# A change to a kernel

A Trainium2 kernel in raw Bass. Each change is traced through the code before it is run; then its result is given, and at the end why.

## The inputs

From the reference program:

~~~python
kernel_name = 'mk_gnn_preln_d2_gnn_r64_96c50f'
~~~

The reference program's inputs, by name, type and shape:

~~~text
x: float32 [50000, 128]
src: int32 [12500]
dst: int32 [12500]
edge_attr_128: float32 [12500, 128]
edge_weight1: float32 [12500, 1]
L0_gnn_W_in: float32 [128, 128]
L0_gnn_b_in: float32 [128]
L0_gnn_Wq: float32 [2, 128, 128]
L0_gnn_bq: float32 [2, 128]
L0_gnn_Wk: float32 [2, 128, 128]
L0_gnn_bk: float32 [2, 128]
L0_gnn_Wv: float32 [2, 128, 128]
L0_gnn_bv: float32 [2, 128]
L0_gnn_We: float32 [2, 1, 128]
L0_gnn_Wskip: float32 [2, 128, 128]
L0_gnn_bskip: float32 [2, 128]
L0_gnn_Wbeta: float32 [2, 384, 1]
L0_gnn_bn_gamma: float32 [2, 128]
L0_gnn_bn_beta: float32 [2, 128]
L1_gnn_u: float32 [64, 128]
L1_gnn_W1a: float32 [256, 256]
L1_gnn_b1a: float32 [256]
L1_gnn_W1b: float32 [256, 128]
L1_gnn_b1b: float32 [128]
L1_gnn_W2a: float32 [384, 256]
L1_gnn_b2a: float32 [256]
L1_gnn_W2b: float32 [256, 128]
L1_gnn_b2b: float32 [128]
~~~

## The kernel

This version passes the check below. Parts that the changes do not touch are left out, as marked.

~~~python
from collections import namedtuple
from contextlib import ExitStack, contextmanager
import concourse.bass as bass
from concourse import mybir
ALU = mybir.AluOpType
ACT = mybir.ActivationFunctionType
F32 = mybir.dt.float32
I32 = mybir.dt.int32
NODES, EDGES, D, HEADS, LAYERS = 50000, 12500, 128, 4, 2
HD = D // HEADS
TILE, TILES = 125, 4
CH = TILE * TILES
NCHUNK, ECHUNK = NODES // CH, EDGES // CH
SPLIT = 112
EPS = 1e-5
BIG = 1.0e37
MAPW = 16
NOWHERE = 1 << 20
AHEAD = 16
def Group(**named):
    return namedtuple("Group", named)(**named)
def made(k):
    return k + AHEAD + 1
def pipeline(eng, n, unroll, stages, peel=0):
    head = max(lag for lag, _ in stages) + peel
    turns = (n - head) // unroll
# ... lines 27 to 30 left out
    for t in range(head):
        peeled(t)
    with eng.Fori(0, turns) as i:
        for s in range(unroll):
            for lag, stage in stages:
                d = head + s - lag
                stage(unroll * i + d, d % unroll, i + d // unroll)
# ... lines 38 to 44 stand in the diff
        if at:
            begin.append((sems[-1], at))
        return sems[-1]
    def start(eng):
        for s, at in begin:
            eng.sem_inc(s, at)
    with ExitStack() as ctx:
        yield Group(
            sb=lambda n, s, d=F32: ctx.enter_context(nc.sbuf_tensor(f"{name}_{n}", s, d)),
            ps=lambda n, s=(128, 512): ctx.enter_context(nc.psum_tensor(f"{name}_{n}", list(s), F32)),
            stage=lambda n: sem(n, AHEAD),
            count=lambda n: sem(n),
            loaded=lambda n, u: [sem(f"{n}{s}") for s in range(u)],
# ... lines 58 to 64 stand in the diff
    sp.sem_inc(seen, 1)
def rows_of(table, row0):
    return table[bass.ds(row0, CH), :].rearrange("(p j) f -> p (j f)", j=TILES)
# ... lines 68 to 80 left out
def tile_cols(t, j, ordered):
    return t[:, j:CH:TILES] if ordered else t[:, j * TILE:(j + 1) * TILE]
def by_tile(ps):
# ... lines 84 to 93 stand in the diff
        gate_cols = ph.sb("gate_cols", [128, LAYERS, 2])
        ucol = ph.sb("ucol", [128, 1])
        b2a = ph.sb("b2a", [128, 2])
        w2u = ph.sb("w2u", [128, 256])
        ones = ph.sb("ones", [128, D])
        dsti = ph.sb("dsti", [TILE, ECHUNK, TILES], I32)
# ... lines 100 to 109 stand in the diff
        @block.sync
        def _(sp):
            def load(dst, src):
                sp.dma_start(dst, src).then_inc(loaded, 16)
# ... lines 114 to 167 stand in the diff
            pool.memset(w.blocks[:], 0.0).then_inc(ones_made, 1)
            pool.memset(w.power[:], -0.5).then_inc(ones_made, 1)
            pool.memset(w.eps[:], EPS).then_inc(ones_made, 1)
            pool.memset(w.two[:], 2.0).then_inc(ones_made, 1)
# ... lines 172 to 177 stand in the diff
            def after(ins):
                nonlocal n
                n += 1
                ins.then_inc(dve_made, 1)
                dve.wait_ge(dve_made, n)
            dve.wait_ge(loaded, all_loaded)
# ... lines 184 to 187 left out
            for l in range(LAYERS):
                after(dve.tensor_tensor(gate_cols[:, l, 0:1], beta3[:, l, 0:1], beta3[:, l, 2:3], ALU.add))
                after(dve.tensor_tensor(gate_cols[:, l, 1:2], beta3[:, l, 1:2], beta3[:, l, 2:3], ALU.subtract))
                after(dve.tensor_scalar(w.gate_out[:, l], ones[:], gate_cols[:, l, 0:1], None, ALU.mult))
                after(dve.tensor_scalar(gate_x[:, l], ones[:], gate_cols[:, l, 1:2], None, ALU.mult))
            dve.wait_ge(pe_made, 1)
            after(dve.tensor_copy(wskipT[:].rearrange("p l f -> p (l f)"), ps[:, 0:LAYERS * D]))
            dve.wait_ge(pe_made, 2)
            after(dve.tensor_copy(w.gate_h[:].rearrange("p l f -> p (l f)"), psg[:, 0:LAYERS * D]))
# ... lines 197 to 202 stand in the diff
            after(dve.tensor_scalar(endi[:].rearrange("p c j -> p (c j)"), f2[:], float(NOWHERE), None, ALU.add))
            dve.sem_inc(dve_made, 99 - n)
        @block.tensor
        def _(pe):
            pe.wait_ge(loaded, all_loaded)
            pe.wait_ge(ones_made, 8)
            for l in range(LAYERS):
                last = pe.transpose(ps[:, l * D:(l + 1) * D], w.Wskip[:, l], w.ident[:])
            last.then_inc(pe_made, 1)
            pe.wait_ge(dve_made, 4 * LAYERS + 1)
            for l in range(LAYERS):
                pe.matmul(psg[:, l * D:(l + 1) * D], wskipT[:, l], gate_x[:, l], start=True, stop=True)
                pe.matmul(psg[:, LAYERS * D + l:LAYERS * D + l + 1], gate_x[:, l], w.bskip[:, l:l + 1], start=True, stop=True)
            for h in range(2):
                last = pe.matmul(psg[:, 300 + h:301 + h], w2u[:, h * 128:(h + 1) * 128], ucol[:], start=True, stop=True)
            last.then_inc(pe_made, 1)
# ... lines 219 to 235 left out
        last = pe.transpose(ps[:, j * TILE:(j + 1) * TILE], rows[:, j], ident[0:TILE, 0:TILE])
    last.then_inc(sem, 1)
def to_rows(pe, ps, t, ident, ordered, sem):
# ... lines 239 to 248 stand in the diff
        st = ph.sb("st", [TILE, 2, TILES, 6])
        mv = ph.sb("mv", [TILE, U, TILES, 2])
        ve, rstd, nb = (ph.sb(n, [TILE, U, TILES]) for n in ("ve", "rstd", "nb"))
        h0, sig = ph.sb("h0", [128, 2, CH]), ph.sb("sig", [128, 2, CH])
        h1, y = ph.sb("h1", [128, U, CH]), ph.sb("y", [128, U, CH])
        win = ph.sb("win", [128, CH + 2], I32)
        cont, ywn = ph.sb("cont", [128, CH]), ph.sb("ywn", [128, CH])
        psT, psW, psX, psZ = ([ph.ps(f"{n}{s}") for s in range(2)] for n in ("psT", "psW", "psX", "psZ"))
        x_loaded = ph.loaded("x_loaded", U)
        index_loaded, win_loaded = ph.loaded("index_loaded", 2), ph.count("win_loaded")
# ... lines 259 to 261 left out
        m = Group(**{n: ph.stage(n + "_made") for n in names.split()})
# ... lines 263 to 265 left out
        def kept(q, r, back=0):
            q -= back
            if q < 0:
                q, r = q + U, r - 1
            return made(5 * r + min(q, DST))
        with nc.Block() as block:
            @block.sync
            def _(sp):
                ph.start(sp)
                def load(k, q, r):
                    if q < DST:
                        hold(sp, ph.seen, m.xn, made(k - U))
                        move_rows(sp, flat(x, q), rows_of(a["x"], chunk(q, r)), x_loaded[q])
                def load_index(end, r):
                    if not (isinstance(r, int) and r == 0):
                        hold(sp, ph.seen, x_loaded[DST + end], x_full(DST) * r)
                    sp.dma_start(index[:, end], index_slot(a["src" if end else "dst"], r * CH)).then_inc(index_loaded[end], 16)
                def load_dst(k, q, r):
                    if q == 0:
                        load_index(0, r)
# ... lines 286 to 289 left out
                    if q == DST:
                        hold(sp, ph.seen, x_loaded[q], x_full(q) * (r + 1))
                        move_rows(sp, rows_of(scratch.xd, r * CH), flat(x, q), xd_stored)
# ... lines 293 to 298 stand in the diff
                    hold(sp, ph.seen, m.h1, made(k))
                    sp.dma_start(cols_of(table, chunk(q, r)), h1[:, q]).then_inc(h1_stored[q], 16)
                def store_y(k, q, r):
                    if q != SRC:
                        hold(sp, ph.seen, m.y, kept(q, r))
# ... lines 304 to 309 stand in the diff
                    if q != SRC:
                        sp.wait_ge(y_stored[q], 16 + 16 * (chunks // U))
            @block.gpsimd
            def _(pool):
                def fetch(k, q, r):
# ... lines 315 to 323 left out
                    for j in (2 * half, 2 * half + 1):
                        pool.indirect_dma_start(x[:, to, j], None, a["x"], bass.IndirectOffsetOnAxis(index[:, end, j:j + 1], 0),
                                                bounds_check=NODES - 1, oob_is_err=False).then_inc(x_loaded[to], 16)
# ... lines 327 to 334 left out
            def _(dve):
# ... lines 336 to 347 left out
                def make_h1(k, q, r):
                    dve.wait_ge(m.w_in, made(k))
                    if q != SRC:
                        dve.wait_ge(m.xz, kept(q, r, U))
                    dve.wait_ge(h1_stored[q], 16 * r + 16)
                    dve.tensor_scalar(h1[:, q], psW[q % 2][:, 0:CH], w.b_in[:, 0:1], 0.0, ALU.add, ALU.max).then_inc(m.h1, 1)
                def make_y(k, q, r):
                    if q == SRC:
                        return
                    dve.wait_ge(m.sig, kept(q, r))
                    dve.wait_ge(m.ystats, kept(q, r, U))
                    dve.wait_ge(y_stored[q], 16 * r + 16)
                    dve.scalar_tensor_tensor(out=y[:, q], in0=psX[q % 2][:, 0:CH], scalar=w.bskip[:, 0:1],
                                             in1=sig[:, q % 2], op0=ALU.add, op1=ALU.mult).then_inc(m.y, 1)
                def ystats(k, q, r):
                    if q == SRC:
                        return
                    if q < DST:
                        dve.wait_ge(m.y, kept(q, r))
# ... lines 367 to 372 left out
                    dve.wait_ge(m.y, kept(q, r))
                    dve.wait_ge(m.ystats, kept(q, r, 1))
# ... lines 375 to 379 left out
            def _(pe):
# ... lines 381 to 384 left out
                def first(k, q, r):
# ... lines 386 to 388 left out
                def skip(k, q, r):
# ... lines 390 to 392 left out
                    pe.wait_ge(m.y, kept(q, r, 2))
                    pe.matmul(psZ[q % 2][:, 0:CH], w.gate_h[:, 0], h1[:, q], start=True, stop=True)
                    pe.matmul(psX[q % 2][:, 0:CH], w.Wskip[:, 0], h1[:, q], start=True, stop=True).then_inc(m.xz, 1)
                pipeline(pe, chunks, U, [(5, turn), (7, first), (9, skip)])
            @block.scalar
            def _(act):
# ... lines 399 to 409 left out
                def make_sig(k, q, r):
                    if q == SRC:
                        return
                    act.wait_ge(m.xz, kept(q, r))
                    act.wait_ge(m.y, kept(q, r, 2))
                    act.activation(sig[:, q % 2], psZ[q % 2][:, 0:CH], ACT.Sigmoid, bias=w.gate_b[:, 0:1]).then_inc(m.sig, 1)
                pipeline(act, chunks, U, [(6, make_h0), (4, make_xn), (10, make_sig)])
def batch_norm_params(nc, w, l):
    with phase(nc, f"bn{l}") as ph, nc.Block() as block:
        done, pool_done = ph.count("dve_done"), ph.count("pool_done")
# ... lines 420 to 423 left out
        ratio = EDGES / NODES
        @block.vector
        def _(dve):
# ... lines 427 to 449 left out
        def _(pool):
            pool.wait_ge(done, 12)
            pool.tensor_tensor(rs[:, 1:2], rs[:, 0:1], w.power[:, 0:1], ALU.pow).then_inc(pool_done, 1)
def dense_second(nc, a, w, scratch):
    U = 8
    with phase(nc, "second") as ph:
# ... lines 456 to 467 left out
        src, src_row = ph.sb("src", [TILE, NCHUNK], I32), ph.sb("src_row", [TILE, NCHUNK], I32)
# ... lines 469 to 471 left out
        with nc.Block() as block:
            @block.sync
            def _(sp):
                ph.start(sp)
                sp.dma_start(src[:], a["src"].rearrange("(p t) -> p t", t=NCHUNK)).then_inc(src_loaded, 16)
                def load(t, q, r):
                    hold(sp, ph.seen, m.bn, made(2 * t + 1 - U))
                    sp.dma_start(pair_cols(yin, q), cols_of(scratch.yT, t * 2 * CH, 2 * CH)).then_inc(y_loaded[q], 16)
                    hold(sp, ph.seen, m.h2, made(2 * t + 1 - U))
                    sp.dma_start(pair_cols(hin, q), cols_of(scratch.hT, t * 2 * CH, 2 * CH)).then_inc(h_loaded[q], 16)
                def store_rows(t, q, r):
                    hold(sp, ph.seen, m.rows, made(2 * t + 1))
                    dst = pair_rows(scratch.h2, t * 2 * CH)
                    sp.dma_start(dst[0:SPLIT], pair(rows, q)[0:SPLIT]).then_inc(rows_stored[q], 16)
                    sp.dma_start(dst[SPLIT:TILE], pair(rows, q)[SPLIT:TILE]).then_inc(rows_stored2[q], 16)
# ... lines 487 to 493 left out
                for sems in (rows_stored, rows_stored2, y_stored):
                    for q in range(U // 2):
                        sp.wait_ge(sems[q], 16 + 16 * len(range(q, NCHUNK // 2, U // 2)))
            @block.scalar
            def _(act):
                def bn(k, q, r):
                    act.wait_ge(y_loaded[q // 2], 16 * r + 16)
                    act.wait_ge(m.h2, made(k - 2))
                    act.activation(act1[:, q % 2], yin[:, q], ACT.Relu, bias=w.bn[:, 1:2], scale=w.bn[:, 0:1]).then_inc(m.bn, 1)
                def make_rows(k, q, r):
                    act.wait_ge(m.turned, made(k))
                    act.wait_ge(rows_stored[q // 2], 16 * r + 16)
                    act.wait_ge(rows_stored2[q // 2], 16 * r + 16)
                    act.copy(flat(rows, q), psR[q % 2][0:TILE]).then_inc(m.rows, 1)
                def make_sig(k, q, r):
                    act.wait_ge(m.xz, made(k))
                    act.wait_ge(m.y, made(k - 2))
                    act.activation(sig[:, q % 2], psZ[q % 2][:, 0:CH], ACT.Sigmoid, bias=w.gate_b[:, 1:2]).then_inc(m.sig, 1)
                pipeline(act, NCHUNK, U, [(3, make_sig), (0, bn), (3, make_rows)])
            @block.gpsimd
            def _(pool):
                def look_up(k, q, r):
                    pool.wait_ge(m.si, made(k))
                    pool.wait_ge(m.row, made(k - U))
                    pool.sem_inc(ph.seen, 1)
                    pool.indirect_dma_start(entry[:, q], None, scratch.node_map, bass.IndirectOffsetOnAxis(si[:, q], 0),
                                            bounds_check=NODES - 1, oob_is_err=False).then_inc(looked_up[q], 16)
                pipeline(pool, NCHUNK, U, [(0, look_up)])
            @block.vector
            def _(dve):
                def take_index(k, q, r):
                    dve.wait_ge(m.row, made(k - U))
                    dve.tensor_copy(si[:, q], src[:, bass.ds(k, 1)]).then_inc(m.si, 1)
# ... lines 527 to 546 left out
            def _(pe):
                def turn(k, q, r):
                    pe.wait_ge(m.rows, made(k - 2))
                    to_rows(pe, psR[q % 2], h2[:, q], w.ident, False, m.turned)
                def skip(k, q, r):
                    pe.wait_ge(m.h2, made(k))
                    pe.wait_ge(m.y, made(k - 2))
                    pe.matmul(psZ[q % 2][:, 0:CH], w.gate_h[:, 1], h2[:, q], start=True, stop=True)
                    pe.matmul(psX[q % 2][:, 0:CH], w.Wskip[:, 1], h2[:, q], start=True, stop=True).then_inc(m.xz, 1)
                pipeline(pe, NCHUNK, U, [(2, skip), (2, turn)])
def dense_last(nc, a, w, scratch, out):
    U = 8
    with phase(nc, "last") as ph:
# ... lines 560 to 594 left out
        with nc.Block() as block:
            @block.sync
            def _(sp):
                ph.start(sp)
                def load(t, q, r):
                    hold(sp, ph.seen, m.bn, made(2 * t + 1 - U))
                    sp.dma_start(pair_cols(yin, q), cols_of(scratch.yT, t * 2 * CH, 2 * CH)).then_inc(y_loaded[q], 16)
                    hold(sp, ph.seen, m.xh, made(2 * t + 1 - U))
                    move_rows(sp, pair(hin, q), pair_rows(scratch.h2, t * 2 * CH), x_loaded[q])
                    move_rows(sp, pair(xin, q), pair_rows(a["x"], t * 2 * CH), x_loaded[q])
                def store_x1(t, q, r):
                    hold(sp, ph.seen, m.x1, made(2 * t + 1))
                    dst = pair_rows(scratch.x1, t * 2 * CH)
                    sp.dma_start(dst[0:SPLIT], pair(x1, q)[0:SPLIT]).then_inc(x1_stored[q], 16)
                    sp.dma_start(dst[SPLIT:TILE], pair(x1, q)[SPLIT:TILE]).then_inc(x1_stored2[q], 16)
                def store_o(t, q, r):
                    hold(sp, ph.seen, m.o, made(2 * t + 1))
                    dst = pair_rows(out, t * 2 * CH)
                    sp.dma_start(dst[0:SPLIT], pair(o, q)[0:SPLIT]).then_inc(o_stored[q], 16)
                    sp.dma_start(dst[SPLIT:TILE], pair(o, q)[SPLIT:TILE]).then_inc(o_stored2[q], 16)
# ... lines 615 to 624 left out
                for s in range(2):
                    sp.wait_ge(e_stored[s], 16 + 32 * len(range(s, ECHUNK, 2)))
                for q in range(U // 2):
                    for sems in (x1_stored, x1_stored2, o_stored, o_stored2):
                        sp.wait_ge(sems[q], 16 + 16 * len(range(q, NCHUNK // 2, U // 2)))
            @block.scalar
            def _(act):
# ... lines 632 to 653 left out
            def _(pool):
                def add_h2(k, q, r):
                    pool.wait_ge(x_loaded[q // 2], 64 * r + 64)
                    pool.wait_ge(m.x1, made(k - 4))
                    pool.tensor_tensor(xh[:, q % 4], xin[:, q], hin[:, q], ALU.add).then_inc(m.xh, 1)
                def make_rstd(k, q, r):
                    pool.wait_ge(m.aggr, made(k))
                    pool.wait_ge(m.xn, made(k - 4))
                    pool.tensor_tensor(ve[:, q % 4], mv[:, q % 4, :, 1], w.eps[0:TILE, 0:TILES], ALU.add).then_inc(m.eps, 1)
                    pool.wait_ge(m.eps, made(k))
                    pool.tensor_tensor(rstd[:, q % 4], ve[:, q % 4], w.power[0:TILE, 0:TILES], ALU.pow).then_inc(m.rstd, 1)
                def add_bias(k, q, r):
                    pool.wait_ge(m.x1, made(k))
                    pool.wait_ge(m.o, made(k - 8))
                    pool.tensor_tensor(x1b[:, q], x1[:, q], w.b2b[:].rearrange("p (o f) -> p o f", o=1).to_broadcast([TILE, TILES, D]), ALU.add).then_inc(m.x1b, 1)
                pipeline(pool, NCHUNK, U, [(0, add_h2), (3, make_rstd), (5, add_bias)])
            @block.vector
            def _(dve):
# ... lines 672 to 720 left out
            def _(pe):
# ... lines 722 to 752 left out
def edge_window(scratch, col0):
    return scratch.dst_pad[0:1, bass.ds(col0, CH + 2)].to_broadcast([128, CH + 2])
# ... lines 755 to 761 left out
def scatter_ends(pool, seen, table, rows, index, sem):
    pool.sem_inc(seen, 1)
    for j in range(TILES):
        pool.indirect_dma_start(table, bass.IndirectOffsetOnAxis(index[:, j:j + 1], 0), rows[:, j], None,
                                bounds_check=table.shape[0] - 1, oob_is_err=False).then_inc(sem, 16)
def steps(n, stages):
    for t in range(n + max(lag for lag, _ in stages)):
# ... lines 769 to 771 left out
def compact_window(scratch):
    t = scratch.dst_pad[0:1, 0:CH + 2]
    return bass.AP(t.tensor, t.offset, [[CH, ECHUNK], [1, CH + 2]])
def cont_window(scratch, col0):
    return scratch.ct[0:1, col0:col0 + CH + 1].to_broadcast([128, CH + 1])
def attention(nc, a, w, scratch, l):
    U, C = 4, ECHUNK
    with phase(nc, f"att{l}") as ph:
        hd, hs = ph.sb("hd", [128, C, CH]), ph.sb("hs", [128, C, CH])
        ew = ph.sb("ew", [1, U, CH])
        qs, prod = ph.sb("qs", [128, 2, CH]), ph.sb("prod", [128, 2, CH])
        sel = ph.sb("sel", [128, C, 128])
        ind = ph.sb("ind", [128, 32])
        cwin = ph.sb("cwin", [128, CH + 2], I32)
# ... lines 786 to 798 left out
        psX, psZ = [bank[4], bank[6]], [bank[5], bank[7]]
        in_loaded, ew_loaded, cont_loaded = (ph.loaded(n, U) for n in ("in_loaded", "ew_loaded", "cont_loaded"))
        win_loaded, made_first = ph.count("win_loaded"), ph.count("made_first")
# ... lines 802 to 808 stand in the diff
        names = "scattered xT hs qk qs prod score weight spread v vs pv o xz gated sig dx gx y yn ystats"
        m = Group(**{n: ph.stage(n + "_made") for n in names.split()})
        compact, shifted, exps_made, ct_stored = (ph.count(n) for n in ("compact_step", "shifted", "exps_made", "ct_stored"))
        loads = 32 if l == 0 else 16
        LAST = C - 1
        with nc.Block() as block:
            @block.sync
            def _(sp):
                ph.start(sp)
                sp.wait_ge(made_first, 1)
                for h in range(HEADS):
                    sp.dma_start(cwin[32 * h:32 * h + C], compact_window(scratch)).then_inc(win_loaded, 16)
                def load_index(k):
# ... lines 822 to 830 stand in the diff
                        hold(sp, ph.seen, in_loaded[q], loads * (k // U))
                    sp.dma_start(hd[:, k], cols_of(scratch.hdT, k * CH)).then_inc(in_loaded[q], 16)
                    if l == 0:
                        sp.dma_start(hs[:, k], cols_of(scratch.hsT, k * CH)).then_inc(in_loaded[q], 16)
                def load_weight(i):
                    k, q = i % C, i % U
                    if i >= U:
                        hold(sp, ph.seen, m.qk if i - U < C else m.v, made((i - U) % C))
# ... lines 839 to 847 left out
                steps(C, [(0, load_index), (0, load), (0, load_weight)])
                if l == 0:
                    sp.wait_ge(compact, 1)
                    sp.dma_start(scratch.ct[0:1, 0:EDGES].rearrange("o (c e) -> (o c) e", e=CH), cont[0:C, 0:CH]).then_inc(ct_stored, 16)
                    sp.dma_start(scratch.ct[0:1, EDGES:EDGES + 1], cont[C - 1:C, CH:CH + 1]).then_inc(ct_stored, 16)
                    sp.wait_ge(ct_stored, 32)
                steps(C, [(0, lambda k: load_weight(C + k)), (0, load_cont), (4, store)])
                for q in range(U):
                    sp.wait_ge(yn_stored[q], 16 + 16 * len(range(q, C, U)))
                    sp.wait_ge(moved[q], 16 * TILES * len(range(q, C, U)))
            @block.tensor
            def _(pe):
                def turn(k):
                    pe.wait_ge(moved[k % U], 16 * TILES * (k // U + 1))
# ... lines 862 to 877 left out
                def value(k):
                    i = C + k
# ... lines 880 to 889 left out
                def skip(k):
                    pe.wait_ge(m.dx, made(k - 2))
                    pe.wait_ge(m.sig, made(k - 2))
                    pe.matmul(psX[k % 2][:, 0:CH], w.Wskip[:, l], hd[:, k], start=True, stop=True)
# ... lines 894 to 897 left out
                steps(C, [(0, turn)] * l + [(l, query_key), (l + 1, score)])
                steps(C, [(0, value), (0, spread), (1, skip), (1, gate)])
            @block.gpsimd
# ... lines 901 to 906 stand in the diff
                    pool.wait_ge(m.xT, made(k - U))
# ... lines 908 to 915 stand in the diff
                steps(C, [(0, fetch)] if l else [(0, scatter), (1, scattered)])
            @block.scalar
            def _(act):
# ... lines 919 to 921 left out
                def query(k):
                    act.wait_ge(m.qk, made(k))
                    act.wait_ge(m.prod, made(k - 2))
                    act.activation(qs[:, k % 2], psQ[k % 2][:, 0:CH], ACT.Identity, bias=w.bq[:, l:l + 1]).then_inc(m.qs, 1)
                def value(k):
                    act.wait_ge(m.v, made(k))
                    act.wait_ge(m.pv, made(k - 2))
                    act.activation(vs[:, k % 2], psV[k % 2][:, 0:CH], ACT.Identity, bias=w.bv[:, l:l + 1]).then_inc(m.vs, 1)
# ... lines 930 to 933 left out
                steps(C, [(0, source)] * l + [(l, query)])
                act.wait_ge(shifted, 1)
                act.activation(ex[:], run[:], ACT.Exp).then_inc(exps_made, 1)
                steps(C, [(0, value), (1, gate)])
            @block.vector
            def _(dve):
# ... lines 940 to 945 left out
                def product(k):
# ... lines 947 to 949 left out
                    dve.scalar_tensor_tensor(out=prod[:, s], in0=psK[s][:, 0:CH], scalar=w.bk[:, l:l + 1], in1=qs[:, s],
                                             op0=ALU.add, op1=ALU.mult).then_inc(m.prod, 1)
                def across(first, second):
                    after(dve.transpose(tr[:, 0], first))
# ... lines 954 to 979 left out
                after(dve.tensor_tensor(sel[:], w.blocks[:].rearrange("p (o m) -> p o m", o=1).to_broadcast([128, C, 128]),
                                        ind[:, 0:C].rearrange("p (c o) -> p c o", o=1).to_broadcast([128, C, 128]), ALU.mult))
                steps(C, [(0, product)])
                def across(values, z, keep, op):
# ... lines 984 to 986 left out
                    first, none = (ALU.add, -BIG) if op == ALU.max else (ALU.mult, 0.0)
                    after(dve.tensor_tensor_scan(z[:, 0, 30::-1], keep[:, 0, 31:0:-1], tr[:, 0, 31:0:-1], none, first, op))
                    after(dve.tensor_tensor_scan(z[:, 1, 1:32], keep[:, 1, 0:31], tr[:, 1, 0:31], none, first, op))
# ... lines 990 to 1024 left out
                def combine(k):
# ... lines 1026 to 1028 left out
                    dve.scalar_tensor_tensor(out=dx[:, s], in0=psX[s][:, 0:CH], scalar=w.bskip[:, l:l + 1], in1=o[:, s],
# ... lines 1030 to 1041 left out
                steps(C, [(0, weigh), (0, total), (1, combine)])
def edge_update(nc, a, w, scratch, l):
    U = 6
    with phase(nc, f"upd{l}") as ph:
# ... lines 1046 to 1062 left out
        with nc.Block() as block:
            @block.sync
            def _(sp):
                ph.start(sp)
                def load(k, q, r):
                    hold(sp, ph.seen, last_of_slot, made(k - U))
                    hold(sp, ph.seen, m.hn, made(k - U))
                    sp.dma_start(yn[:, q], cols_of(scratch.ydT, col(k))).then_inc(in_loaded[q], 16)
                    sp.dma_start(hd[:, q], cols_of(scratch.hdT, col(k))).then_inc(in_loaded[q], 16)
                    sp.dma_start(win[:, q], edge_window(scratch, col(k))).then_inc(in_loaded[q], 16)
                    if l == 0:
                        sp.dma_start(yw[:, q], cols_of(scratch.ywT, col(k))).then_inc(in_loaded[q], 16)
                    else:
                        sp.dma_start(flat(xd, q), rows_of(scratch.xd, col(k))).then_inc(in_loaded[q], 16)
# ... lines 1077 to 1082 left out
                for q in range(U):
                    sp.wait_ge(hn_stored[q], 16 + 16 * len(range(q, ECHUNK, U)))
                    sp.wait_ge(rows_stored[q], 16 + 32 * len(range(q, ECHUNK, U)))
            @block.vector
            def _(dve):
# ... lines 1088 to 1120 left out
            def _(act):
                def bn(k, q, r):
                    act.wait_ge(m.yb, made(k))
                    act.wait_ge(m.hn, made(k - 2))
                    act.activation(act1[:, q % 2], yb[:, q % 2], ACT.Relu, bias=w.bn[:, 1:2], scale=w.bn[:, 0:1]).then_inc(m.bn, 1)
                    if l == 0:
                        act.wait_ge(m.hw, made(k - 2))
                        act.activation(actw[:, q % 2], yw[:, q], ACT.Relu, bias=w.bn[:, 1:2], scale=w.bn[:, 0:1]).then_inc(m.bnw, 1)
                def make_sig(k, q, r):
                    act.wait_ge(m.xz, made(k))
                    act.wait_ge(m.yw2, made(k - 2))
                    act.activation(sig[:, q % 2], psZ[q % 2][:, 0:CH], ACT.Sigmoid, bias=w.gate_b[:, 1:2]).then_inc(m.sig, 1)
                    act.wait_ge(m.turned, made(k))
                    act.wait_ge(rows_stored[q], 32 * r + 16)
                    act.copy(flat(rows, q), psR[q % 2][0:TILE]).then_inc(m.rows, 1)
                pipeline(act, ECHUNK, U, [(4, make_sig), (1, bn)] if l == 0 else [(1, bn)])
            @block.tensor
            def _(pe):
                def turn(k, q, r):
                    pe.wait_ge(m.hn, made(k))
                    pe.wait_ge(m.rows, made(k - 2))
                    to_rows(pe, psR[q % 2], hn[:, q], w.ident, True, m.turned)
                    if l == 0:
                        pe.wait_ge(m.hw, made(k))
                        pe.wait_ge(m.yw2, made(k - 2))
                        pe.matmul(psZ[q % 2][:, 0:CH], w.gate_h[:, 1], hw[:, q], start=True, stop=True)
                        pe.matmul(psX[q % 2][:, 0:CH], w.Wskip[:, 1], hw[:, q], start=True, stop=True).then_inc(m.xz, 1)
                pipeline(pe, ECHUNK, U, [(3, turn)])
def edge_last(nc, a, w, scratch, out):
    U = 4
    N2 = 2 * TILES
    with phase(nc, "elast") as ph:
# ... lines 1153 to 1175 left out
        idx_loaded, ends_loaded, x_loaded, ea_loaded, run_loaded = (
            ph.loaded(n, U) for n in ("idx_loaded", "ends_loaded", "x_loaded", "ea_loaded", "run_loaded"))
        moved, placed = ph.loaded("moved", U), ph.loaded("placed", U)
# ... lines 1179 to 1182 left out
        with nc.Block() as block:
            @block.sync
            def _(sp):
                ph.start(sp)
                def load(k, q, r):
                    hold(sp, ph.seen, m.stats, made(k - U))
                    sp.dma_start(si[:, q], index_slot(scratch.src_row, k * CH)).then_inc(idx_loaded[q], 16)
                    hold(sp, ph.seen, m.xb, made(k - U))
                    hold(sp, ph.seen, m.xn, made(k - U))
                    sp.dma_start(x[:, q, 0:TILES].rearrange("p j f -> p (j f)"), rows_of(scratch.x1, NODES + k * CH)).then_inc(x_loaded[q], 16)
# ... lines 1193 to 1198 left out
                def load_ends(k, q, r):
                    if not (isinstance(r, int) and r == 0):
                        hold(sp, ph.seen, placed[q], per * r)
                    sp.dma_start(ends[:, q], index_slot(scratch.end_index, k * CH)).then_inc(ends_loaded[q], 16)
                pipeline(sp, ECHUNK, U, [(0, load), (1, load_attr), (2, load_run), (5, load_ends)], peel=U)
            @block.gpsimd
            def _(pool):
                def fetch(k, q, r):
                    pool.wait_ge(idx_loaded[q], 16 * r + 16)
# ... lines 1208 to 1224 left out
                pipeline(pool, ECHUNK, U, [(2, make_rstd), (0, fetch), (3, add_bias), (7, place)], peel=U)
                for q in range(U):
                    pool.wait_ge(placed[q], per * len(range(q, ECHUNK, U)))
            @block.vector
            def _(dve):
# ... lines 1230 to 1233 left out
                def stats(k, q, r):
                    dve.wait_ge(moved[q], per * r + per)
# ... lines 1236 to 1246 left out
                def half(k, q, r):
                    dve.wait_ge(m.hidden, made(k))
                    dve.wait_ge(m.psm, made(k - 2))
                    dve.tensor_scalar(hid[:, q % 2, 1], psH[1][:, 0:CH], w.b1a[:, 1:2], 0.0, ALU.add, ALU.max).then_inc(m.hid1, 1)
                def count(k, q, r):
                    s = q % 2
                    dve.wait_ge(run_loaded[q], 16 * r + 16)
                    dve.wait_ge(m.mean, made(k - 2))
                    dve.tensor_tensor(cont[:, s], win[:, q, 1:CH + 1], win[:, q, 0:CH], ALU.is_equal).then_inc(m.cont, 1)
                    dve.wait_ge(m.cont, made(k))
                    dve.wait_ge(m.cnt, made(k - 1))
                    dve.tensor_tensor_scan(cnt[:, s], cont[:, s], ones[:], cnt[:, 1 - s, CH - 1:CH], ALU.mult, ALU.add).then_inc(m.cnt, 1)
                    dve.wait_ge(m.cnt, made(k))
                    dve.reciprocal(rcnt[:, s], cnt[:, s]).then_inc(m.rcnt, 1)
# ... lines 1261 to 1273 left out
                def output(k, q, r):
                    dve.wait_ge(m.o_ps, made(k))
                    dve.wait_ge(m.xb, made(k))
                    if not (isinstance(r, int) and r == 0):
                        dve.wait_ge(placed[q], per * r)
                    dve.tensor_tensor(flat(o, q), psO[0:TILE], flat(xb, q), ALU.add).then_inc(m.o, 1)
                pipeline(dve, ECHUNK, U, [(2, bias), (0, stats), (0, aggr), (6, output), (3, count), (4, total), (5, half2), (3, half)], peel=U)
            @block.tensor
            def _(pe):
# ... lines 1283 to 1326 left out
                pipeline(pe, ECHUNK, U, [(3, turn), (6, output), (4, message), (3, turn_attr), (5, hidden2), (3, hidden)])
            @block.scalar
            def _(act):
# ... lines 1330 to 1338 left out
                def make_msg(k, q, r):
                    act.wait_ge(m.psm, made(k))
                    act.wait_ge(m.tot, made(k - 2))
                    act.activation(msg[:, q % 2], psM[:, 0:CH], ACT.Identity, bias=w.b1b[:, 0:1]).then_inc(m.msg, 1)
# ... lines 1343 to 1346 left out
                def half(k, q, r):
                    act.wait_ge(m.hidden, made(k))
                    act.wait_ge(m.psm, made(k - 2))
                    act.activation(hid[:, q % 2, 0], psH[0][:, 0:CH], ACT.Relu, bias=w.b1a[:, 0:1]).then_inc(m.hid0, 1)
# ... lines 1351 to 1353 left out
                    act.activation(hid2[:, q % 2, 0], psG[0][:, 0:CH], ACT.Relu, bias=w.b2u[:, 0:1]).then_inc(m.hid20, 1)
                pipeline(act, ECHUNK, U, [(3, make_g), (2, make_xn), (4, make_msg), (3, make_eT), (5, half2), (3, half)])
def program(nc, a, out):
# ... lines 1357 to 1363 stand in the diff
        xd=dram("xd_rows", (EDGES, D)), x1d=dram("x1d_rows", (EDGES, D)),
        hdT=dram("hdT", (128, EDGES)), hsT=dram("hsT", (128, EDGES)), ydT=dram("ydT", (128, EDGES)),
        ywT=dram("ywT", (128, EDGES)))
    with ExitStack() as ctx:
        sb = lambda n, s, d=F32: ctx.enter_context(nc.sbuf_tensor(n, s, d))
        L = LAYERS
        w = Group(
            W_in=sb("W_in", [128, D]), Wq=sb("Wq", [128, L, D]), Wk=sb("Wk", [128, L, D]), Wv=sb("Wv", [128, L, D]),
            Wskip=sb("Wskip", [128, L, D]), We=sb("We", [1, L, D]), gate_h=sb("gate_h", [128, L, D]),
            gate_out=sb("gate_out", [128, L, D]), heads=sb("heads", [128, D + 32]), blocks=sb("blocks", [128, D]), ident=sb("ident", [128, 128]),
            W1a=sb("W1a", [128, 2, 256]), W1b=sb("W1b", [128, 2, D]), W2a=sb("W2a", [128, 2, 256]),
            W2b=sb("W2b", [128, 2, D]), b_in=sb("b_in", [128, 1]), bq=sb("bq", [128, L]), bk=sb("bk", [128, L]),
            bv=sb("bv", [128, L]), bskip=sb("bskip", [128, L]), gamma=sb("gamma", [128, L]), beta=sb("beta", [128, L]),
            gate_b=sb("gate_b", [128, L]), gate_bh=sb("gate_bh", [128, L]), b1a=sb("b1a", [128, 2]),
            b1b=sb("b1b", [128, 1]), b2u=sb("b2u", [128, 2]), b2b=sb("b2b", [TILE, D]),
# ... lines 1379 to 1386 stand in the diff
        dense_second(nc, a, w, scratch)
        attention(nc, a, w, scratch, 1)
        batch_norm_params(nc, w, 1)
        dense_last(nc, a, w, scratch, out)
        edge_last(nc, a, w, scratch, out)
_INS = ['x', 'src', 'dst', 'edge_attr_128', 'edge_weight1', 'L0_gnn_W_in', 'L0_gnn_b_in', 'L0_gnn_Wq', 'L0_gnn_bq',
        'L0_gnn_Wk', 'L0_gnn_bk', 'L0_gnn_Wv', 'L0_gnn_bv', 'L0_gnn_We', 'L0_gnn_Wskip', 'L0_gnn_bskip',
        'L0_gnn_Wbeta', 'L0_gnn_bn_gamma', 'L0_gnn_bn_beta', 'L1_gnn_u', 'L1_gnn_W1a', 'L1_gnn_b1a', 'L1_gnn_W1b',
        'L1_gnn_b1b', 'L1_gnn_W2a', 'L1_gnn_b2a', 'L1_gnn_W2b', 'L1_gnn_b2b']
def kernel(**inputs):
# ... lines 1397 to 1406 left out
    out = nc.dram_tensor("out", (NODES, D), F32, kind="ExternalOutput").ap()
    program(nc, args, out)
    return _run(nc, [arrays], core_ids=[0]).results[0]["out"]
~~~

## The check

Each version is built for the chip and then run in the instruction-level simulator with its race detector on. The run must end, and the outputs must be finite and agree with the reference within bounds. A version can fail by a data race, a semaphore race, a deadlock, NaN or inf, wrong values, a read of memory that it has not written, or a refusal by the build. The simulator fills memory that was never written with NaN and refuses most reads of bytes that still belong to an earlier tile.

## Change 1, to the kernel above

~~~diff
--- before.py
+++ after.py
@@ -38,7 +38,7 @@
     for t in range(head + unroll * turns, n + head - peel):
         peeled(t)
 @contextmanager
-def phase(nc, name):
+def phase(nc, name, also=()):
     sems, begin = [], []
     def sem(n, at=0):
         sems.append(nc.alloc_semaphore(f"{name}_{n}"))
@@ -58,7 +58,7 @@
             stored=lambda n, u: [sem(f"{n}{s}", 16) for s in range(u)],
             seen=sem("sp_seen"), start=start)
         nc.all_engine_barrier()
-        nc.clear_and_free_semaphores(sems)
+        nc.clear_and_free_semaphores(sems + list(also))
         nc.all_engine_barrier()
 def hold(sp, seen, sem, value):
     sp.wait_ge(sem, value)
@@ -84,10 +84,10 @@
     return ps[:, 0:CH].rearrange("f (j p) -> f j p", j=TILES)
 def in_order(t, ordered):
     return t.rearrange("f (p j) -> f j p", j=TILES) if ordered else t.rearrange("f (j p) -> f j p", j=TILES)
-def prepare(nc, a, w, scratch):
+def prepare(nc, a, w, scratch, early):
     with phase(nc, "prep") as ph, nc.Block() as block:
         loaded, ones_made, pool_made = ph.count("loaded"), ph.count("ones_made"), ph.count("pool_made")
-        dve_made, pe_made, act_made, written = (ph.count(n) for n in ("dve_made", "pe_made", "act_made", "written"))
+        dve_made, pe_made, dst_loaded = (ph.count(n) for n in ("dve_made", "pe_made", "dst_loaded"))
         beta3 = ph.sb("beta3", [128, LAYERS, 3])
         wskipT = ph.sb("wskipT", [128, LAYERS, D])
         gate_x = ph.sb("gate_x", [128, LAYERS, D])
@@ -100,10 +100,7 @@
         nxt = ph.sb("nxt", [TILE, ECHUNK, TILES], I32)
         f1 = ph.sb("f1", [TILE, ECHUNK * TILES])
         f2 = ph.sb("f2", [TILE, ECHUNK * TILES])
-        endi = ph.sb("endi", [TILE, ECHUNK, TILES], I32)
-        ident_map = ph.sb("ident_map", [TILE, NODES // TILE, MAPW], I32)
-        edge_rows = ph.sb("edge_rows", [TILE, ECHUNK, TILES, MAPW], I32)
-        minus1 = ph.sb("minus1", [1, 2], I32)
+        endi, ident_map, minus1, written, padded = early.endi, early.ident_map, early.minus1, early.written, early.padded
         ps = ph.ps("small")
         psg = ph.ps("gate")
         n_loads = []
@@ -114,54 +111,58 @@
                 n_loads.append(1)
             load(w.W_in[:], a["L0_gnn_W_in"])
             for l in range(LAYERS):
+                load(w.Wskip[:, l], a["L0_gnn_Wskip"][l])
+            load(w2u[:], a["L1_gnn_W2a"][256:384])
+            with nc.allow_non_contiguous_dma(reason="one word a partition"):
+                load(beta3[:], a["L0_gnn_Wbeta"].rearrange("l (t f) o -> f l (t o)", t=3))
+                load(ucol[:], a["L1_gnn_u"][0:1].rearrange("o f -> f o"))
+                load(b2a[:], a["L1_gnn_b2a"].rearrange("(h f) -> f h", h=2))
+                load(w.b_in[:], a["L0_gnn_b_in"].rearrange("(f o) -> f o", o=1))
+                load(w.bskip[:], a["L0_gnn_bskip"].rearrange("l f -> f l"))
+            for l in range(LAYERS):
                 load(w.Wq[:, l], a["L0_gnn_Wq"][l])
                 load(w.Wk[:, l], a["L0_gnn_Wk"][l])
                 load(w.Wv[:, l], a["L0_gnn_Wv"][l])
-                load(w.Wskip[:, l], a["L0_gnn_Wskip"][l])
             load(w.W1a[:], a["L1_gnn_W1a"].rearrange("(b k) m -> k b m", k=128))
             load(w.W1b[:], a["L1_gnn_W1b"].rearrange("(b k) m -> k b m", k=128))
             load(w.W2a[:], a["L1_gnn_W2a"][0:256].rearrange("(b k) m -> k b m", k=128))
-            load(w2u[:], a["L1_gnn_W2a"][256:384])
             load(w.W2b[:], a["L1_gnn_W2b"].rearrange("(b k) m -> k b m", k=128))
+            sp.wait_ge(pool_made, 3)
+            sp.dma_start(scratch.node_map.rearrange("(p n) w -> p (n w)", p=TILE), ident_map[:].rearrange("p n w -> p (n w)")).then_inc(written, 16)
+            sp.wait_ge(dve_made, 99)
+            sp.dma_start(scratch.end_index.rearrange("(c p j) -> p c j", p=TILE, j=TILES), endi[:]).then_inc(written, 16)
+        @block.scalar
+        def _(act):
+            def load(dst, src):
+                act.dma_start(dst, src).then_inc(loaded, 16)
+                n_loads.append(1)
+            def load_dst(dst, src):
+                act.dma_start(dst, src).then_inc(dst_loaded, 16)
+            load_dst(dsti[:], a["dst"].rearrange("(c p j) -> p c j", p=TILE, j=TILES))
+            act.wait_ge(pool_made, 1)
+            c_last = ECHUNK - 1
+            head = a["dst"][1:1 + c_last * CH]
+            load_dst(nxt[:, 0:c_last], head.rearrange("(c p j) -> p c j", p=TILE, j=TILES))
+            tail = a["dst"][1 + c_last * CH:1 + c_last * CH + (TILE - 1) * TILES]
+            load_dst(nxt[0:TILE - 1, c_last], tail.rearrange("(p j) -> p j", j=TILES))
+            load_dst(nxt[TILE - 1:TILE, c_last, 0:TILES - 1], a["dst"][EDGES - TILES + 1:EDGES].rearrange("(o j) -> o j", o=1))
+            with nc.allow_non_contiguous_dma(reason="one word a partition"):
+                for name, t in (("bq", w.bq), ("bk", w.bk), ("bv", w.bv),
+                                ("bn_gamma", w.gamma), ("bn_beta", w.beta)):
+                    load(t[:], a["L0_gnn_" + name].rearrange("l f -> f l"))
+                load(w.b1a[:], a["L1_gnn_b1a"].rearrange("(h f) -> f h", h=2))
+                load(w.b1b[:], a["L1_gnn_b1b"].rearrange("(f o) -> f o", o=1))
             load(w.We[:], a["L0_gnn_We"].rearrange("l o f -> o l f"))
             load(w.b2b[:], a["L1_gnn_b2b"].rearrange("(o f) -> o f", o=1).to_broadcast([TILE, D]))
-            with nc.allow_non_contiguous_dma(reason="one word a partition"):
-                load(w.b_in[:], a["L0_gnn_b_in"].rearrange("(f o) -> f o", o=1))
-                for name, t in (("bq", w.bq), ("bk", w.bk), ("bv", w.bv), ("bskip", w.bskip),
-                                ("bn_gamma", w.gamma), ("bn_beta", w.beta)):
-                    load(t[:], a["L0_gnn_" + name].rearrange("l f -> f l"))
-                load(beta3[:], a["L0_gnn_Wbeta"].rearrange("l (t f) o -> f l (t o)", t=3))
-                load(ucol[:], a["L1_gnn_u"][0:1].rearrange("o f -> f o"))
-                load(b2a[:], a["L1_gnn_b2a"].rearrange("(h f) -> f h", h=2))
-                load(w.b1a[:], a["L1_gnn_b1a"].rearrange("(h f) -> f h", h=2))
-                load(w.b1b[:], a["L1_gnn_b1b"].rearrange("(f o) -> f o", o=1))
-            load(dsti[:], a["dst"].rearrange("(c p j) -> p c j", p=TILE, j=TILES))
-            sp.wait_ge(pool_made, 1)
-            c_last = ECHUNK - 1
-            head = a["dst"][1:1 + c_last * CH]
-            load(nxt[:, 0:c_last], head.rearrange("(c p j) -> p c j", p=TILE, j=TILES))
-            tail = a["dst"][1 + c_last * CH:1 + c_last * CH + (TILE - 1) * TILES]
-            load(nxt[0:TILE - 1, c_last], tail.rearrange("(p j) -> p j", j=TILES))
-            load(nxt[TILE - 1:TILE, c_last, 0:TILES - 1], a["dst"][EDGES - TILES + 1:EDGES].rearrange("(o j) -> o j", o=1))
-            sp.wait_ge(pool_made, 2)
-            sp.dma_start(scratch.dst_pad[:, 0:1], minus1[:, 0:1]).then_inc(written, 16)
-            sp.dma_start(scratch.dst_pad[:, EDGES + 1:EDGES + 2], minus1[:, 1:2]).then_inc(written, 16)
-            sp.dma_start(scratch.dst_pad[:, 1:EDGES + 1], a["dst"].rearrange("(o e) -> o e", o=1)).then_inc(written, 16)
-            sp.wait_ge(pool_made, 4)
-            sp.dma_start(scratch.node_map.rearrange("(p n) w -> p (n w)", p=TILE), ident_map[:].rearrange("p n w -> p (n w)")).then_inc(written, 16)
-            for c in range(ECHUNK):
-                sp.dma_start(scratch.edge_row[c * CH:(c + 1) * CH].rearrange("(p j) w -> p (j w)", j=TILES),
-                             edge_rows[:, c].rearrange("p j w -> p (j w)")).then_inc(written, 16)
-            sp.wait_ge(dve_made, 99)
-            sp.dma_start(scratch.end_index.rearrange("(c p j) -> p c j", p=TILE, j=TILES), endi[:]).then_inc(written, 16)
-            sp.wait_ge(written, 16 * (5 + ECHUNK))
+            act.wait_ge(pool_made, 2)
+            act.dma_start(scratch.dst_pad[:, 0:1], minus1[:, 0:1]).then_inc(padded, 16)
+            act.dma_start(scratch.dst_pad[:, EDGES + 1:EDGES + 2], minus1[:, 1:2]).then_inc(padded, 16)
+            act.dma_start(scratch.dst_pad[:, 1:EDGES + 1], a["dst"].rearrange("(o e) -> o e", o=1)).then_inc(padded, 16)
         all_loaded = 16 * len(n_loads)
         @block.gpsimd
         def _(pool):
             pool.memset(nxt[:], -1).then_inc(pool_made, 1)
             pool.memset(minus1[:], -1).then_inc(pool_made, 1)
-            pool.iota(ident_map[:], [[1, NODES // TILE], [0, MAPW]], base=0, channel_multiplier=NODES // TILE).then_inc(pool_made, 1)
-            pool.iota(edge_rows[:], [[CH, ECHUNK], [1, TILES], [0, MAPW]], base=NODES, channel_multiplier=TILES).then_inc(pool_made, 1)
             pool.memset(ones[:], 1.0).then_inc(ones_made, 1)
             pool.memset(w.ident[:], 0.0).then_inc(ones_made, 1)
             pool.memset(w.heads[:], 0.0).then_inc(ones_made, 1)
@@ -172,6 +173,7 @@
             pool.wait_ge(ones_made, 7)
             pool.affine_select(out=w.ident[:], in_=w.ident[:], compare_op=ALU.not_equal, fill=1.0, base=0,
                                pattern=[[-1, 128]], channel_multiplier=1).then_inc(ones_made, 1)
+            pool.iota(ident_map[:], [[1, NODES // TILE], [0, MAPW]], base=0, channel_multiplier=NODES // TILE).then_inc(pool_made, 1)
         @block.vector
         def _(dve):
             n = 0
@@ -197,6 +199,7 @@
             after(dve.tensor_copy(w.gate_b[:], psg[:, LAYERS * D:LAYERS * D + LAYERS]))
             after(dve.tensor_scalar(w.gate_bh[:], w.gate_b[:], 0.5, None, ALU.mult))
             after(dve.tensor_tensor(w.b2u[:], psg[:, 300:302], b2a[:], ALU.add))
+            dve.wait_ge(dst_loaded, 64)
             d, e = dsti[:].rearrange("p c j -> p (c j)"), nxt[:].rearrange("p c j -> p (c j)")
             after(dve.tensor_tensor(f1[:], d, e, ALU.not_equal))
             after(dve.scalar_tensor_tensor(out=f2[:], in0=d, scalar=float(-NOWHERE), in1=f1[:], op0=ALU.add, op1=ALU.mult))
@@ -239,10 +242,10 @@
     for j in range(TILES):
         last = pe.transpose(ps[0:TILE, j * D:(j + 1) * D], tile_cols(t, j, ordered), ident[:])
     last.then_inc(sem, 1)
-def first_layer_in(nc, a, w, scratch):
+def first_layer_in(nc, a, w, scratch, early):
     U, DST, SRC = 6, 4, 5
     chunks = NCHUNK + 2 * ECHUNK
-    with phase(nc, "first") as ph:
+    with phase(nc, "first", (early.written, early.padded)) as ph:
         index = ph.sb("index", [TILE, 2, TILES], I32)
         x = ph.sb("x", [TILE, U, TILES, D])
         xn = ph.sb("xn", [TILE, 2, TILES, D])
@@ -293,6 +296,8 @@
                 def load_window(k, q, r):
                     if q == DST:
                         hold(sp, ph.seen, m.ywn, made(r - 1))
+                        if isinstance(r, int) and r == 0:
+                            sp.wait_ge(early.padded, 16 * 3)
                         sp.dma_start(win[:], edge_window(scratch, r * CH)).then_inc(win_loaded, 16)
                 def store_h(k, q, r):
                     table = scratch.hT if q < DST else scratch.hdT if q == DST else scratch.hsT
@@ -304,6 +309,7 @@
                         sp.dma_start(cols_of(scratch.yT if q < DST else scratch.ywT, chunk(q, r)), y[:, q]).then_inc(y_stored[q], 16)
                 load_index(0, 0)
                 pipeline(sp, chunks, U, [(-1, load_dst), (0, load_src), (0, load), (2, store_x), (7, load_window), (9, store_h), (13, store_y)])
+                sp.wait_ge(early.written, 16 * 2)
                 sp.wait_ge(xd_stored, 16 + 32 * ECHUNK)
                 for q in range(U):
                     sp.wait_ge(h1_stored[q], 16 + 16 * (chunks // U))
@@ -802,7 +808,7 @@
         idx = ph.sb("idx", [TILE, U, TILES], I32)
         idx_loaded, moved = ph.loaded("idx_loaded", U), ph.loaded("moved", U)
         if l == 0:
-            er = ph.sb("er", [TILE, U, TILES, MAPW], I32)
+            er = ph.sb("er", [TILE, C, TILES, MAPW], I32)
         else:
             rows = ph.sb("rows", [TILE, U, TILES, D])
         yn_stored = ph.stored("yn_stored", U)
@@ -822,9 +828,6 @@
                     q = k % U
                     hold(sp, ph.seen, m.xT if l else m.scattered, made(k - U))
                     sp.dma_start(idx[:, q], index_slot(scratch.src_row if l else scratch.end_index, k * CH)).then_inc(idx_loaded[q], 16)
-                    if l == 0:
-                        sp.dma_start(er[:, q].rearrange("p j w -> p (j w)"), scratch.edge_row[k * CH:(k + 1) * CH, :].rearrange(
-                            "(p j) w -> p (j w)", j=TILES)).then_inc(idx_loaded[q], 16)
                 def load(k):
                     q = k % U
                     if k >= U:
@@ -901,6 +904,9 @@
             def _(pool):
                 pool.memset(cwin[:, 1:CH + 2], -1)
                 pool.memset(cwin[:, 0:1], -2).then_inc(made_first, 1)
+                if l == 0:
+                    pool.iota(er[:], [[CH, C], [1, TILES], [0, MAPW]], base=NODES, channel_multiplier=TILES).then_inc(made_first, 1)
+                    pool.wait_ge(made_first, 2)
                 def fetch(k):
                     q = k % U
                     pool.wait_ge(idx_loaded[q], 16 * (k // U) + 16)
@@ -908,8 +914,8 @@
                     gather(pool, ph.seen, rows[:, q], scratch.h2, idx[:, q], moved[q])
                 def scatter(k):
                     q = k % U
-                    pool.wait_ge(idx_loaded[q], 32 * (k // U) + 32)
-                    scatter_ends(pool, ph.seen, scratch.node_map, er[:, q], idx[:, q], moved[q])
+                    pool.wait_ge(idx_loaded[q], 16 * (k // U) + 16)
+                    scatter_ends(pool, ph.seen, scratch.node_map, er[:, k], idx[:, q], moved[q])
                 def scattered(k):
                     pool.wait_ge(moved[k % U], 16 * TILES * (k // U + 1))
                     pool.sem_inc(m.scattered, 1)
@@ -1357,7 +1363,7 @@
     dram = lambda n, s, d=F32: nc.dram_tensor(n, s, d, kind="Internal").ap()
     scratch = Group(
         dst_pad=dram("dst_pad", (1, EDGES + 2), I32), ct=dram("ct", (1, EDGES + 1)), end_index=dram("end_index", (EDGES,), I32),
-        node_map=dram("node_map", (NODES, MAPW), I32), edge_row=dram("edge_row", (EDGES, MAPW), I32),
+        node_map=dram("node_map", (NODES, MAPW), I32),
         src_row=dram("src_row", (EDGES,), I32),
         hT=dram("hT", (128, NODES)), yT=dram("yT", (128, NODES)),
         h2=dram("h2_rows", (NODES + EDGES, D)), x1=dram("x1_rows", (NODES + EDGES, D)),
@@ -1379,8 +1385,12 @@
             power=sb("power", [128, 2 * TILES]), eps=sb("eps", [128, 2 * TILES]), two=sb("two", [128, 1]),
             ystats=sb("ystats", [128, 6 * NCHUNK]), ends=sb("ends", [128, 6 * ECHUNK]), wends=sb("wends", [128, 6 * ECHUNK]),
             bn=sb("bn", [128, 2]))
-        prepare(nc, a, w, scratch)
-        first_layer_in(nc, a, w, scratch)
+        with ExitStack() as opening:
+            kept = lambda n, s: opening.enter_context(nc.sbuf_tensor(n, s, I32))
+            early = Group(endi=kept("endi", [TILE, ECHUNK, TILES]), ident_map=kept("ident_map", [TILE, NODES // TILE, MAPW]),
+                          minus1=kept("minus1", [1, 2]), written=nc.alloc_semaphore("maps_written"), padded=nc.alloc_semaphore("dst_padded"))
+            prepare(nc, a, w, scratch, early)
+            first_layer_in(nc, a, w, scratch, early)
         attention(nc, a, w, scratch, 0)
         batch_norm_params(nc, w, 0)
         edge_update(nc, a, w, scratch, 0)
~~~

### Trace

1. The hunks in order:
   - `phase` takes `also` and clears those semaphores at its end.
   - `prepare` takes `early` and drops `act_made`. It adds `dst_loaded` and takes `endi, ident_map, minus1, written, padded` from `early`. `edge_rows` goes.
   - SP loads are reordered. An ACT block takes the `dst` loads, part of the small loads and the three `dst_pad` stores.
   - SP's final wait on `written` goes. The `ident_map` iota moves behind `affine_select`.
   - DVE gains `wait_ge(dst_loaded, 64)`.
   - `first_layer_in` waits on `padded` before its first window and on `written` near its end.
   - In attention 0, `er` grows from U to C slots and is made by iota. The `er` load goes, and the `idx_loaded` target halves.
   - `edge_row` goes. `program` opens a stack for the carried tensors.

2. Load counting. Does `all_loaded` cover both queues? SP's `load` and ACT's `load` both append to `n_loads`, and `all_loaded = 16 * len(n_loads)` is formed after both blocks. PE and DVE wait for that full total, so which DMA lands first does not matter. Each name of the old small-load list is found once: `b_in`, `bskip`, `beta3`, `ucol`, `b2a` on SP; `bq, bk, bv, bn_gamma, bn_beta, b1a, b1b, We, b2b` on ACT. Every large weight also remains. The Trainium skill's DMA page gives ACT the hardware descriptor path, and none of these transfers casts, so the issuing engine is legal.

3. `dst` path. `load_dst` is called four times (`dsti`, then `nxt[:, 0:24]`, `nxt[0:124, 24]` and `nxt[124:125, 24, 0:3]`), giving 64. The three `nxt` pieces are disjoint and follow `act.wait_ge(pool_made, 1)`, which the `nxt` memset raises. The last word of `nxt` keeps -1. DVE waits for 64 just before `f1` reads both tensors. Lines 184 to 187 are left out; no printed DVE line ahead of the new wait touches `dsti` or `nxt`.

4. Pool counts. `pool_made` is 1 after `nxt`, 2 after `minus1`, and 3 after the `ident_map` iota. SP waits for 3 before reading `ident_map`; ACT waits for 2 before reading `minus1`. Could moving the iota hang something? `pool.wait_ge(ones_made, 7)` needs `ones, ident, heads, blocks, power, eps, two`, seven memsets all earlier on Pool. Nothing there depends on SP or ACT, so no cycle forms. Could a later increment stand in for the first? Each core takes Pool instructions in turn, and an instruction completes only when all eight are done, per the GPSIMD page of the Trainium skill. The memset of `nxt` therefore completes no later than the next one.

5. What survives the prep barrier? DMAs on `written` (two) and `padded` (three). Their SBUF sources are `ident_map`, `endi` and `minus1`, all held by `opening` until `first_layer_in` returns. Their semaphores are not in prep's `sems`, so the clear leaves them alone. DMAs on `loaded` and `dst_loaded` are finished, since DVE waited for both totals. `dve_made` reaches 99 by `sem_inc(dve_made, 99 - n)`, the last `after` having waited already.

6. First consumer of `dst_pad`. NCHUNK=100 and ECHUNK=25, so chunks=150. `load_window` has lag 7 and head is 13. For k=4, q=4=DST, it runs at t=11, a peeled trip, where r is the integer 0. The condition holds, and SP waits for 48 before the DMA. Is the wait lost if r is symbolic? Turn i=0, s=0 starts at d=13-7=6, past k=4, and k=10 comes later on the same SP stream. The total is exactly three DMAs times 16, so all three writes have landed.

7. Consumers of `node_map` and `end_index`. Attention 0 reads `end_index` and scatters into `node_map`. `sp.wait_ge(early.written, 16 * 2)` stands before the end of first's block; two DMAs give 32. The barrier in `phase` follows, then the clear of `written` and `padded`. Both were waited at their full values, so neither clear can meet a late increment. Tensor release follows the same barrier.

8. Space in first. `ident_map` adds 400*16*4 = 25,600 bytes, `endi` 400, `minus1` 8. Printed buffers of first come to about 55 KB and `w` to about 20 KB, far below the skill's roughly 208 KiB.
   - In attention, `er` is 25*4*16*4 = 6,400 bytes instead of 1,024. Are two 50,000-byte residents a risk? The l=1 branch places `rows` of 4*4*128*4 = 8,192 in the same position, larger than the new `er`. Lines 786 to 798 are left out, so the full sum cannot be formed.

9. `er` values. Old memory held NODES + 500c + 4p + j at row c*500 + 4p + j, read back by `(p j)`. The new iota writes NODES + 500c + 4p + j at `er[p, c, j, :]`, with the value repeated 16 times. Chunk 0, p=3, j=2 gives 50014 both ways; chunk 24, p=124, j=3 gives 62499 both ways. `er[:, k]` is [125, 4, 16], so `rows[:, j]` keeps its shape.

10. `made_first`. The second `cwin` memset raises it to 1, and the iota to 2. SP's wait for 1 is met by the memset by the completion argument of step 4; the iota cannot overtake it. Pool waits for 2 before the first scatter, which orders the DMA's read of `er` behind the iota on every core. It also settles the increment before the phase clear.

11. `idx_loaded` now gets one DMA per chunk. k=0: 16; k=4: 32; k=24 (q=0): 16*6+16 = 112, from seven loads of slot 0. The targets match. Reuse of `idx` still holds on `m.scattered` at `made(k - U)`. `er` has a slot for each chunk and is never rewritten, so it needs no guard. `edge_row` has no printed user left, and `act_made` has none either; left-out lines cannot be inspected.

12. Forecast. No fault is met first on any printed path. The riskiest new access is the `dst_pad` window read in first, whose writes cross the prep barrier; `sp.wait_ge(early.padded, 16 * 3)` in a peeled trip closes it. The carried map stores are closed by the wait for 32. What doubt remains lies in left-out lines and in how the clear treats the two added semaphores. The version is expected to pass.

Verdict before the run: it passes the check (chance of passing: 88 in 100).

### Result

The version passed the check. It also gave the right result on a Trainium2 chip.

## Why change 1 passed

A near version failed with a semaphore race:

~~~text
SemaphoreRace: SP (I-301) waits for semaphore $100 maps_written >= 48, which can be met by Activation (I-92) (incremented it to 16), Activation (I-93) (incremented it to 32), Activation (I-94) (incremented it to 48) and also by Activation (I-94) (incremented it to 48), SP (I-72) (incremented it to 64), SP (I-74) (incremented it to 80): on hardware the wait may pass after either.
~~~

From that version to this one (the hunks that bear on the fault; 3 others are left out):

~~~diff
--- before.py
+++ after.py
@@ -101,5 +101,5 @@
         f1 = ph.sb("f1", [TILE, ECHUNK * TILES])
         f2 = ph.sb("f2", [TILE, ECHUNK * TILES])
-        endi, ident_map, minus1, written = early.endi, early.ident_map, early.minus1, early.written
+        endi, ident_map, minus1, written, padded = early.endi, early.ident_map, early.minus1, early.written, early.padded
         ps = ph.ps("small")
         psg = ph.ps("gate")
@@ -156,7 +156,7 @@
             load(w.b2b[:], a["L1_gnn_b2b"].rearrange("(o f) -> o f", o=1).to_broadcast([TILE, D]))
             act.wait_ge(pool_made, 2)
-            act.dma_start(scratch.dst_pad[:, 0:1], minus1[:, 0:1]).then_inc(written, 16)
-            act.dma_start(scratch.dst_pad[:, EDGES + 1:EDGES + 2], minus1[:, 1:2]).then_inc(written, 16)
-            act.dma_start(scratch.dst_pad[:, 1:EDGES + 1], a["dst"].rearrange("(o e) -> o e", o=1)).then_inc(written, 16)
+            act.dma_start(scratch.dst_pad[:, 0:1], minus1[:, 0:1]).then_inc(padded, 16)
+            act.dma_start(scratch.dst_pad[:, EDGES + 1:EDGES + 2], minus1[:, 1:2]).then_inc(padded, 16)
+            act.dma_start(scratch.dst_pad[:, 1:EDGES + 1], a["dst"].rearrange("(o e) -> o e", o=1)).then_inc(padded, 16)
         all_loaded = 16 * len(n_loads)
         @block.gpsimd
@@ -298,5 +298,5 @@
                         hold(sp, ph.seen, m.ywn, made(r - 1))
                         if isinstance(r, int) and r == 0:
-                            sp.wait_ge(early.written, 16 * 3)
+                            sp.wait_ge(early.padded, 16 * 3)
                         sp.dma_start(win[:], edge_window(scratch, r * CH)).then_inc(win_loaded, 16)
                 def store_h(k, q, r):
@@ -310,5 +310,5 @@
                 load_index(0, 0)
                 pipeline(sp, chunks, U, [(-1, load_dst), (0, load_src), (0, load), (2, store_x), (7, load_window), (9, store_h), (13, store_y)])
-                sp.wait_ge(early.written, 16 * 5)
+                sp.wait_ge(early.written, 16 * 2)
                 sp.wait_ge(xd_stored, 16 + 32 * ECHUNK)
                 for q in range(U):
@@ -1389,5 +1389,5 @@
             kept = lambda n, s: opening.enter_context(nc.sbuf_tensor(n, s, I32))
             early = Group(endi=kept("endi", [TILE, ECHUNK, TILES]), ident_map=kept("ident_map", [TILE, NODES // TILE, MAPW]),
-                          minus1=kept("minus1", [1, 2]), written=nc.alloc_semaphore("maps_written"))
+                          minus1=kept("minus1", [1, 2]), written=nc.alloc_semaphore("maps_written"), padded=nc.alloc_semaphore("dst_padded"))
             prepare(nc, a, w, scratch, early)
             first_layer_in(nc, a, w, scratch, early)
~~~

The place most likely to break is the first `dst_pad` window in `first_layer_in`. Prep no longer waits for its DRAM stores. Three stores from ACT and two from SP are now awaited inside the next phase.

In the near version all five raised `maps_written`, and SP waited for 48 before reading the window. The message shows ACT's I-92, I-93 and I-94 reaching 48, with SP's I-72 and I-74 able to contribute too. The count of 48 could therefore be met without all three `dst_pad` stores having landed. The rule is in the message: "on hardware the wait may pass after either". The Trainium skill agrees, since DMAs complete in no fixed order and DMAs that share a semaphore can fill each other's count.

In the passing version the ACT stores do `.then_inc(padded, 16)`, and SP does `sp.wait_ge(early.padded, 16 * 3)`. Only those three increment it, so 48 means all of them. The map stores keep `written`, and two of them give exactly the 32 of `sp.wait_ge(early.written, 16 * 2)`.

Both waits take full totals and precede first's end barrier. The clear of `(early.written, early.padded)` and the release of the carried tensors follow it. Whether the near version cleared `maps_written` is not printed, since three hunks are left out. Its message names only the wait, so no run shown tells what a missing clear alone would do.

The trace in hindsight. The forecast was right. Step 6 decided it: "The total is exactly three DMAs times 16" on `padded`. Step 5 supplied the split, two DMAs on `written` and three on `padded`, and step 7 closed the 32 and the clears. The trace did not spell out the failure that a single shared semaphore would bring, but its count excludes it. The numbers recount: 150 chunks, 25,600 and 6,400 bytes, 62499, and 112 from seven loads. Step 8 left attention's space sum open because of left-out lines; the build settles that it fits. Steps 3 and 11 leaned on left-out lines for other users of `dsti`, `nxt` and `edge_row`; the pass shows no harmful one. The doubt about clearing the two added semaphores is settled by the simulator and the chip run.

To carry over. When DMA completion waits move out of a phase, list every DMA that increments each carried semaphore. Unless the other DMAs' increments are ordered after the wait or after the increments that it counts, a wait for only some of those DMAs needs a semaphore of its own, waited at its full total before the read and before the clear.
